# A change to a kernel

A Trainium2 kernel in Tile for eight cores. Each change is traced through the code before it is run; then its result is given, and at the end why.

## The inputs

From the reference program:

~~~python
kernel_name = 'mk_seq_preln_d1_jaxref_r4_0068f0'
~~~

The reference program's inputs, by name, type and shape, before any split over the cores:

~~~text
L0_attn_x_in: bfloat16 [4, 2048, 256]
L0_attn_W_in: bfloat16 [256, 512]
L0_attn_W_x: bfloat16 [256, 288]
L0_attn_W_dt: bfloat16 [256, 256]
L0_attn_b_dt: bfloat16 [256]
L0_attn_A_log: bfloat16 [256, 16]
L0_attn_D_param: bfloat16 [256]
L0_attn_W_out: bfloat16 [256, 256]
L0_attn_ln_g: bfloat16 [256]
L0_attn_ln_b: bfloat16 [256]
L0_ffn_W_r: bfloat16 [256, 256]
L0_ffn_W_k: bfloat16 [256, 256]
L0_ffn_W_v: bfloat16 [256, 256]
L0_ffn_mu_r: bfloat16 [256]
L0_ffn_mu_k: bfloat16 [256]
~~~

## The kernel

This version passes the check below. Lines that stand in the diff are not repeated here, as marked.

~~~python
from contextlib import ExitStack
import numpy as np
from concourse import bass, mybir
from concourse.libnrt import (
    PhysicalAddress,
    get_dma_mask_from_physical,
    logical_to_physical_core_id,
)
F32 = mybir.dt.float32
BF = mybir.dt.bfloat16
AF = mybir.ActivationFunctionType
OP = mybir.AluOpType
B, L, D, N = 4, 2048, 256, 16
EPS = 1e-5
CH = [256, 512, 512, 512, 256]
NCH = len(CH)
ST = [sum(CH[:k]) for k in range(NCH)]
TM = max(CH)
HM = TM // 2
def input_shard_spec():
    return {
        "L0_attn_x_in": (("core_a", "core_b"), None, None),
        "L0_attn_W_dt": (None, "hbm"),
        "L0_attn_b_dt": ("hbm",),
        "L0_attn_A_log": ("hbm", None),
        "L0_attn_D_param": ("hbm",),
    }
def _routes(arm):
    rank = arm.logical % 8
    first = arm.logical - rank
    out = {}
    for r in range(8):
        ph = logical_to_physical_core_id(first + r, arm.node_id_4 & 1, trn_type="TRN2")
        out[r] = (PhysicalAddress.from_phys(ph), get_dma_mask_from_physical(arm.pa.phys, ph))
    return rank, out
def _pick(mask, n):
    m, k = 0, 0
    for e in range(16):
        if mask >> e & 1 and k < n:
            m |= 1 << e
            k += 1
    return m
def kernel(tc, ins, outs):
    nc = tc.nc
    x = ins["L0_attn_x_in"][0]
    W_in, W_x, W_dt = ins["L0_attn_W_in"], ins["L0_attn_W_x"], ins["L0_attn_W_dt"]
    out = outs[0]
    ident_np = np.eye(128, dtype=np.float32)
    mask_np = (np.arange(128)[:, None] % 32 == np.arange(32)[None, :]).astype(np.float32)
    mask_np = np.repeat(mask_np, N, axis=1)
    consts = nc.inline_tensor(np.concatenate([ident_np, mask_np], 1).astype(mybir.dt.np(BF)), name="c_ident")
# ... lines 52 to 60 stand in the diff
        PSH = es.enter_context(tc.psum_pool(name="psh", bufs=2))
        PST = es.enter_context(tc.psum_pool(name="pst", bufs=2))
        DR = es.enter_context(tc.tile_pool(name="dr", bufs=2, space=bass.MemoryType.DRAM))
        mm = nc.tensor.matmul
        V_, S_, G_ = nc.vector, nc.scalar, nc.gpsimd
        xt = P1.tile([128, L // 128, D], BF, name="xt")
        def load_x(a, b):
            nc.sync.dma_start(out=xt[:, a // 128:b // 128, :], in_=x[a:b, :].rearrange("(t p) d -> p t d", p=128))
        wx_n = P1.tile([128, 2, 288], BF, name="wx_n")
        win_n = P1.tile([128, 2, 256], BF, name="win_n")
        wdt = P1.tile([128, 2, 128], BF, name="wdt")
        wxo = P1.tile([128, 2, 128], BF, name="wxo")
        wzo = P1.tile([128, 2, 128], BF, name="wzo")
        bdt = P1.tile([128, 1], BF, name="bdt")
        alog = P1.tile([128, N], BF, name="alog")
# ... lines 76 to 91 stand in the diff
        mu = P1.tile([128, 2, 2], BF, name="mu")
        gb = P1.tile([128, 2, 256], BF, name="gb")
        gcol = P1.tile([128, 2], BF, name="gcol")
        xo = P1.tile([128, L // 256, D], BF, name="xo")
        wout_n = P1.tile([128, 2, 256], BF, name="wout_n")
        for nm in ("W_r", "W_k", "W_v"):
            wn[nm] = P1.tile([128, 2, 256], BF, name=f"n_{nm}")
        def late_loads():
            nc.sync.dma_start(out=wout_n[:], in_=ins["L0_attn_W_out"][:, :].rearrange("(c p) e -> p c e", p=128))
            nc.sync.dma_start(out=gb[:, 0, :], in_=ins["L0_attn_ln_g"][:].partition_broadcast(128))
            nc.sync.dma_start(out=gb[:, 1, :], in_=ins["L0_attn_ln_b"][:].partition_broadcast(128))
            nc.sync.dma_start(out=gcol[:], in_=ins["L0_attn_ln_g"][:].rearrange("(c p) -> p c", p=128))
            for nm in ("W_k", "W_r", "W_v"):
                nc.sync.dma_start(out=wn[nm][:], in_=ins["L0_ffn_" + nm][:, :].rearrange("(c p) e -> p c e", p=128))
            nc.sync.dma_start(out=mu[:, 0, :], in_=ins["L0_ffn_mu_r"][:].rearrange("(c p) -> p c", p=128))
            nc.sync.dma_start(out=mu[:, 1, :], in_=ins["L0_ffn_mu_k"][:].rearrange("(c p) -> p c", p=128))
            load_x(ST[2], L)
            for k in range(NCH):
                h = CH[k] // 2
                nc.sync.dma_start(out=xo[:, ST[k] // 256:(ST[k] + CH[k]) // 256, :], in_=x[bass.ds(dd * h + ST[k], h), :].rearrange("(t p) d -> p t d", p=128))
        hT = P1.tile([128, 2, L], BF, name="hT")
        yg = P1.tile([128, L], BF, name="yg")
        dl = P1.tile([128, L], F32, name="dl")
        uTz = []
        for i in range(2):
            t = P1.tile([128, 4, TM // 128, 128], BF, name=f"uTz{i}")
            V_.memset(t[:], 0.0)
            uTz.append(t)
        G = [P1.tile([128, 2, CH[k] // 2], BF, name=f"G{k}") for k in range(NCH)]
        HA = [P1.tile([128, 2], BF, name=f"HA{k}") for k in range(NCH)]
        G_.memset(HA[0][:], 0.0)
        OUTT = nc.dram_tensor("OUTT", [4 * L + 4 * TM, D], BF)
        OUT = [OUTT[4 * ST[k]:4 * (ST[k] + CH[k]), :].rearrange("(r t p) d -> r t p d", r=8, p=128) for k in range(NCH)]
        mh = P1.tile([128, TM // 128], F32, name="mh")
        V_.memset(mh[:], -0.5)
        def rstd(dst, var, nt, name):
            ve = P2.tile([128, TM // 128], F32, name="ve_" + name, tag="ve")
            V_.tensor_scalar(ve[:, 0:nt], var, EPS, None, op0=OP.add)
            G_.tensor_tensor(out=dst, in0=ve[:, 0:nt], in1=mh[:, 0:nt], op=OP.pow)
        def tp4(src, name):
            ps = PSH.tile([128, 2, 256], BF, name="ps_" + name, tag="h")
            for cc in range(2):
                for rc in range(2):
                    nc.tensor.transpose(ps[:, cc, rc * 128:(rc + 1) * 128], src[:, rc, cc * 128:(cc + 1) * 128], ident)
            return ps
        wxT = P1.tile([128, 2, 256], BF, name="wxT")
        winT = P1.tile([128, 2, 256], BF, name="winT")
        V = P1.tile([128, 2, 160], BF, name="V")
        Fw = P1.tile([128, 2, 160], BF, name="Fw")
# ... lines 141 to 203 stand in the diff
            nc.sync.dma_start(out=OUTT[4 * L:4 * L + 4 * TM, :].rearrange("(p q) d -> p q d", p=128), in_=zer[:, None, :].to_broadcast([128, nz, 256]))
            yield
        hd = {k: {} for k in range(NCH)}
        def headA(k):
            T = CH[k]
            nt, l0 = T // 128, ST[k]
# ... lines 210 to 253 stand in the diff
            nc.sync.dma_start(out=cdr[:, 0:T], in_=csb[:, 0:T])
            Cb = []
            for q in range(4):
                cq = PC.tile([128, 4, TM], BF, name=f"Cb{k}_{q}", tag="Cb")
# ... lines 258 to 285 stand in the diff
                if j % 2:
# ... lines 287 to 335 stand in the diff
                rank, rt = _routes(arm)
                for r in (rank, rank ^ 1):
                    pa, mk = rt[r]
                    off = ST[k] + (r % 2) * h
                    cc.remote_dma(G[k][:, rank % 2, :], yg[:, off:off + h], remote_sem=sem, pid=pa.pnc, routing_id=pa.rid, dma_engine_mask=mk)
            cc.wait_inc(sem, 32, acquire=[G[k][:]])
        def halo_exchange(cc, k, hl, sems):
            for arm in tc.SwitchCoreId([mybir.EngineType.Pool], n=256):
                rank, rt = _routes(arm)
                to = k + rank % 2
                if to < NCH:
                    pa, mk = rt[rank ^ 1]
                    cc.remote_dma(HA[to][:], hl[:], remote_sem=sems[to], pid=pa.pnc, routing_id=pa.rid, dma_engine_mask=mk)
                if rank % 2 or k:
                    cc.wait_inc(sems[k], 16, acquire=[HA[k][:]])
        def gather(cc, k, o, sem):
            for arm in tc.SwitchCoreId([mybir.EngineType.Pool], n=256):
                rank, rt = _routes(arm)
                pa, mk = rt[0]
                m = _pick(mk, 8)
                cc.remote_dma(OUT[k][rank].rearrange("t p d -> p t d"), o, remote_sem=sem, pid=pa.pnc, routing_id=pa.rid, dma_engine_mask=m)
                if rank == 0:
                    cc.wait_inc(sem, 64, acquire=[OUT[k]])
        def store(k):
            a, n = 4 * ST[k], 4 * CH[k]
# ... lines 361 to 377 stand in the diff
            mv2 = P2.tile([128, NM, 2], F32, name=f"tm2{k}", tag="tm2")
            rs2 = P2.tile([128, NM], F32, name=f"tr2{k}", tag="tr2")
            nm2 = P2.tile([128, NM], F32, name=f"tn2{k}", tag="tn2")
# ... lines 381 to 419 stand in the diff
                for c in range(2):
# ... lines 421 to 486 stand in the diff
~~~

## The check

Each version is built for the chip and then run in the instruction-level simulator with its race detector on. The run must end, and the outputs must be finite and agree with the reference within bounds. A version can fail by a data race, a semaphore race, a deadlock, NaN or inf, wrong values, a read of memory that it has not written, or a refusal by the build. The simulator fills memory that was never written with NaN and refuses most reads of bytes that still belong to an earlier tile. Tile gives a tile its slot at its first write; tiles of one tag take their slots in the order in which the code first writes them, while other ready work may be reordered; a deadlock over slots is found when the kernel is built.

## Change 1, to the kernel above

~~~diff
--- before.py
+++ after.py
@@ -52,9 +52,10 @@
     pid = nc.sync.partition_id()
     dd = pid % 2
     with ExitStack() as es:
+        es.enter_context(tc.manual_schedule())
         P1 = es.enter_context(tc.sbuf_pool(name="p1", bufs=1))
         P2 = es.enter_context(tc.sbuf_pool(name="p2", bufs=2))
-        P3 = es.enter_context(tc.sbuf_pool(name="p3", bufs=3))
+        P3 = es.enter_context(tc.sbuf_pool(name="p3", bufs=4))
         PC = es.enter_context(tc.sbuf_pool(name="pc", bufs=6))
         PSB = es.enter_context(tc.psum_pool(name="psb", bufs=2))
         PSY = es.enter_context(tc.psum_pool(name="psy", bufs=2))
@@ -76,16 +77,16 @@
         cst = P1.tile([128, 128 + 32 * N], BF, name="cst")
         dbc = P1.tile([128, 128], BF, name="dbc")
         nc.scalar.dma_start(out=wx_n[:], in_=W_x[:, :].rearrange("(c p) e -> p c e", p=128))
+        nc.gpsimd.dma_start(out=cst[:], in_=consts[:, :])
         load_x(0, CH[0])
-        nc.gpsimd.dma_start(out=cst[:], in_=consts[:, :])
         nc.sync.dma_start(out=win_n[:], in_=W_in[:, 0:256].rearrange("(c p) e -> p c e", p=128))
         nc.sync.dma_start(out=wdt[:], in_=W_dt[:, :].rearrange("(c p) e -> p c e", p=128))
+        nc.sync.dma_start(out=bdt[:], in_=ins["L0_attn_b_dt"][:].rearrange("(p o) -> p o", o=1))
         nc.sync.dma_start(out=wxo[:], in_=W_in[:, bass.ds(dd * 128, 128)].rearrange("(c p) e -> p c e", p=128))
         nc.sync.dma_start(out=alog[:], in_=ins["L0_attn_A_log"][:, :])
-        nc.sync.dma_start(out=bdt[:], in_=ins["L0_attn_b_dt"][:].rearrange("(p o) -> p o", o=1))
+        nc.sync.dma_start(out=dbc[:], in_=ins["L0_attn_D_param"][:].partition_broadcast(128))
+        load_x(CH[0], ST[2])
         nc.sync.dma_start(out=wzo[:], in_=W_in[:, bass.ds(dd * 128 + 256, 128)].rearrange("(c p) e -> p c e", p=128))
-        load_x(CH[0], ST[2])
-        nc.sync.dma_start(out=dbc[:], in_=ins["L0_attn_D_param"][:].partition_broadcast(128))
         ident = cst[:, 0:128]
         mask = cst[:, 128:128 + 32 * N].rearrange("p (l n) -> p l n", n=N)
         wn = {}
@@ -141,63 +142,45 @@
         wxD = P1.tile([128, 2, 128], BF, name="wxD")
         Aneg = P1.tile([128, N], F32, name="Aneg")
         bdtf = P1.tile([128, 1], F32, name="bdtf")
-        def prep():
-            V_.tensor_copy(out=wxT[:], in_=tp4(wx_n, "wxT")[:])
-            S_.copy(out=winT[:], in_=tp4(win_n, "winT")[:])
-            vps = PSH.tile([128, 2, 128], F32, name="vps", tag="h")
-            for mc in range(2):
-                for kc in range(2):
-                    mm(vps[:, mc, :], lhsT=wxT[:, kc, mc * 128:(mc + 1) * 128], rhs=wdt[:, kc, :], start=kc == 0, stop=kc == 1)
-            V_.tensor_copy(out=V[:, :, 0:128], in_=vps[:])
-            G_.tensor_copy(out=V[:, :, 128:160], in_=wx_n[:, :, 256:288])
-            fps = PSH.tile([128, 2, 160], F32, name="fps", tag="h")
-            for mc in range(2):
-                for kc in range(2):
-                    mm(fps[:, mc, :], lhsT=winT[:, kc, mc * 128:(mc + 1) * 128], rhs=V[:, kc, :], start=kc == 0, stop=kc == 1)
-            V_.tensor_copy(out=Fw[:], in_=fps[:])
-            G_.tensor_copy(out=bdtf[:], in_=bdt[:])
-            S_.activation(out=Aneg[:], in_=alog[:], func=AF.Exp)
-            G_.tensor_scalar(Aneg[:], Aneg[:], -1.0, None, op0=OP.mult)
-            G_.tensor_tensor(out=wxD[:], in0=wxo[:], in1=dbc[:, None, :].to_broadcast([128, 2, 128]), op=OP.mult)
-        Wt = {}
+        muf = P1.tile([128, 2, 2], F32, name="muf")
+        mo = P1.tile([128, 2, 2], F32, name="mo")
+        gcf = P1.tile([128, 2], F32, name="gcf")
+        wst = P1.tile([128, 2, 6], F32, name="wst")
+        wmv = P1.tile([128, 2, 2], F32, name="wmv")
+        wo = P1.tile([128, 2, 256], BF, name="wo")
+        wog = P1.tile([128, 2, 256], BF, name="wog")
+        Dg = P1.tile([128, 2, 128], BF, name="Dg")
+        RA = P1.tile([128, 2, 256], BF, name="RA")
+        RB = P1.tile([128, 2, 256], BF, name="RB")
+        KA = P1.tile([128, 2, 256], BF, name="KA")
+        KB = P1.tile([128, 2, 256], BF, name="KB")
+        WV = P1.tile([128, 2, 256], BF, name="WV")
         def tail_prep():
-            late_loads()
-            yield
-            muf = P1.tile([128, 2, 2], F32, name="muf")
             G_.tensor_copy(out=muf[:], in_=mu[:])
-            mo = P1.tile([128, 2, 2], F32, name="mo")
             G_.tensor_scalar(mo[:], muf[:], -1.0, 1.0, op0=OP.mult, op1=OP.add)
-            gcf = P1.tile([128, 2], F32, name="gcf")
             G_.tensor_copy(out=gcf[:], in_=gcol[:])
             yield
-            wst = P1.tile([128, 2, 6], F32, name="wst")
-            wmv = P1.tile([128, 2, 2], F32, name="wmv")
             for c in range(2):
                 V_.bn_stats(out=wst[:, c, :], in_=wout_n[:, c, :])
                 V_.bn_aggr(out=wmv[:, c, :], in_=wst[:, c, :])
-            wo = P1.tile([128, 2, 256], BF, name="wo")
+                yield
             for c in range(2):
                 V_.tensor_scalar(wo[:, c, :], wout_n[:, c, :], wmv[:, c, 0:1], 0.5, op0=OP.subtract, op1=OP.mult)
-            wog = P1.tile([128, 2, 256], BF, name="wog")
-            G_.tensor_tensor(out=wog[:], in0=wo[:], in1=gb[:, 0:1, :].to_broadcast([128, 2, 256]), op=OP.mult)
-            Dg = P1.tile([128, 2, 128], BF, name="Dg")
+            yield
             for c in range(2):
+                G_.tensor_tensor(out=wog[:, c, :], in0=wo[:, c, :], in1=gb[:, 0, :], op=OP.mult)
                 G_.tensor_scalar(Dg[:, c, :], ident, gcf[:, c:c + 1], None, op0=OP.mult)
-            Wt.update(o=wo, og=wog, Dg=Dg)
-            yield
-            for i, nm in enumerate(("W_r", "W_k")):
+                yield
+            for i, (nm, a, b) in enumerate((("W_r", RA, RB), ("W_k", KA, KB))):
                 ps = tp4(wn[nm], nm)
-                a = P1.tile([128, 2, 256], BF, name=f"A_{nm}")
-                b = P1.tile([128, 2, 256], BF, name=f"B_{nm}")
+                yield
                 for kc in range(2):
                     V_.tensor_scalar(a[:, kc, :], ps[:, kc, :], muf[:, i, kc:kc + 1], None, op0=OP.mult)
                     S_.activation(out=b[:, kc, :], in_=ps[:, kc, :], func=AF.Copy, scale=mo[:, i, kc:kc + 1])
-                Wt[nm] = (a, b)
-                yield
+                    yield
             ps = tp4(wn["W_v"], "W_v")
-            v = P1.tile([128, 2, 256], BF, name="T_v")
-            V_.tensor_scalar(v[:], ps[:], 0.5, None, op0=OP.mult)
-            Wt["v"] = v
+            yield
+            V_.tensor_scalar(WV[:], ps[:], 0.5, None, op0=OP.mult)
             zer = P1.tile([128, 256], BF, name="zer")
             G_.memset(zer[:], 0.0)
             nz = 4 * TM // 128
@@ -210,44 +193,53 @@
             t0 = l0 // 128
             st = P2.tile([128, TM // 128, 6], F32, name=f"st{k}", tag="st")
             mv = P2.tile([128, TM // 128, 2], F32, name=f"mv{k}", tag="mv")
+            rs = P2.tile([128, TM // 128], F32, name=f"rs{k}", tag="rs")
+            nm = P2.tile([128, TM // 128], F32, name=f"nm{k}", tag="nm")
             for t in range(nt):
                 V_.bn_stats(out=st[:, t, :], in_=xt[:, t0 + t, :])
                 V_.bn_aggr(out=mv[:, t, :], in_=st[:, t, :])
-                yield
-            rs = P2.tile([128, TM // 128], F32, name=f"rs{k}", tag="rs")
+                if t % 2:
+                    yield
             rstd(rs[:, 0:nt], mv[:, 0:nt, 1], nt, f"a{k}")
-            nm = P2.tile([128, TM // 128], F32, name=f"nm{k}", tag="nm")
+            yield
             V_.scalar_tensor_tensor(nm[:, 0:nt], mv[:, 0:nt, 0], -1.0, rs[:, 0:nt], op0=OP.mult, op1=OP.mult)
             yield
             h = P2.tile([128, TM // 128, D], BF, name=f"h{k}", tag="h")
             tps = PSH.tile([128, 2, TM], BF, name=f"tps{k}", tag="h")
             for t in range(nt):
                 S_.activation(out=h[:, t, :], in_=xt[:, t0 + t, :], func=AF.Identity, scale=rs[:, t:t + 1], bias=nm[:, t:t + 1])
-                for c in range(2):
-                    nc.tensor.transpose(tps[:, c, t * 128:(t + 1) * 128], h[:, t, c * 128:(c + 1) * 128], ident)
-                yield
+                if t % 2:
+                    yield
+                if t % 2:
+                    for t2 in (t - 1, t):
+                        for c in range(2):
+                            nc.tensor.transpose(tps[:, c, t2 * 128:(t2 + 1) * 128], h[:, t2, c * 128:(c + 1) * 128], ident)
+            yield
             S_.copy(out=hT[:, 0, l0:l0 + T], in_=tps[:, 0, 0:T])
             V_.tensor_copy(out=hT[:, 1, l0:l0 + T], in_=tps[:, 1, 0:T])
-            ho = P2.tile([128, 2, HM], BF, name=f"ho{k}", tag="ho", bufs=3)
-            nc.sync.dma_start(out=ho[:, :, 0:T // 2], in_=hT[:, :, bass.ds(dd * (T // 2) + l0, T // 2)])
-            hd[k]["ho"] = ho
             yield
         def proj(ps, w, sl):
             for c in range(2):
                 mm(ps, lhsT=w(c), rhs=hT[:, c, sl], start=c == 0, stop=c == 1)
         def delta(ks):
-            for k in ks:
-                T, l0 = CH[k], ST[k]
-                sl = slice(l0, l0 + T)
-                dps = PSH.tile([128, TM], F32, name=f"dps{k}", tag="h")
-                proj(dps[:, 0:T], lambda c: Fw[:, c, 0:128], sl)
-                S_.activation(out=dl[:, sl], in_=dps[:, 0:T], func=AF.Softplus, bias=bdtf[:])
+            prev = None
+            for k in list(ks) + [None]:
+                if k is not None:
+                    T, l0 = CH[k], ST[k]
+                    dps = PSH.tile([128, TM], F32, name=f"dps{k}", tag="h")
+                    proj(dps[:, 0:T], lambda c: Fw[:, c, 0:128], slice(l0, l0 + T))
+                if prev is not None:
+                    p, ps = prev
+                    S_.activation(out=dl[:, ST[p]:ST[p] + CH[p]], in_=ps[:, 0:CH[p]], func=AF.Softplus, bias=bdtf[:])
+                prev = (k, dps)
+                if k is not None:
+                    yield
             yield
         def cpath(k):
             T, l0 = CH[k], ST[k]
-            sl = slice(l0, l0 + T)
             cps = PSH.tile([16, TM], F32, name=f"cps{k}", tag="h")
-            proj(cps[:, 0:T], lambda c: Fw[:, c, 144:160], sl)
+            proj(cps[:, 0:T], lambda c: Fw[:, c, 144:160], slice(l0, l0 + T))
+            yield
             csb = P2.tile([16, TM], BF, name=f"csb{k}", tag="csb")
             S_.copy(out=csb[:, 0:T], in_=cps[:, 0:T])
             cdr = DR.tile([16, TM], BF, name=f"cdr{k}", tag="cdr")
@@ -258,28 +250,39 @@
                 nc.sync.dma_start(out=cq[:, :, 0:T], in_=cdr[q * 4:(q + 1) * 4, 0:T].partition_broadcast(128))
                 Cb.append(cq)
             hd[k]["Cb"] = Cb
-            yield
-        def headB(k):
+            ho = P2.tile([128, 2, HM], BF, name=f"ho{k}", tag="ho", bufs=3)
+            nc.sync.dma_start(out=ho[:, :, 0:T // 2], in_=hT[:, :, bass.ds(dd * (T // 2) + l0, T // 2)])
+            hd[k]["ho"] = ho
+            yield
+        def bpath(k):
+            T = CH[k]
+            nt, l0 = T // 128, ST[k]
+            bps = PSH.tile([128, TM // 128, N], F32, name=f"bps{k}", tag="h")
+            for t in range(nt):
+                for c in range(2):
+                    mm(bps[:, t, :], lhsT=hT[:, c, l0 + t * 128:l0 + (t + 1) * 128], rhs=Fw[:, c, 128:144], start=c == 0, stop=c == 1)
+            yield
+            bsb = P2.tile([128, TM // 128, N], BF, name=f"bsb{k}", tag="bsb")
+            S_.copy(out=bsb[:, 0:nt], in_=bps[:, 0:nt])
+            yield
+            Dm = P2.tile([128, TM // 128, 32, N], BF, name=f"Dm{k}", tag="Dm")
+            V_.tensor_tensor(out=Dm[:, 0:nt], in0=mask[:, None].to_broadcast([128, nt, 32, N]), in1=bsb[:, 0:nt, None, :].to_broadcast([128, nt, 32, N]), op=OP.mult)
+            hd[k].update(Dm=Dm)
+            yield
+        def upath(k):
             T = CH[k]
             nt, l0 = T // 128, ST[k]
             sl = slice(l0, l0 + T)
-            bps = PSH.tile([128, TM // 128, N], F32, name=f"bps{k}", tag="h")
-            for t in range(nt):
-                for c in range(2):
-                    mm(bps[:, t, :], lhsT=hT[:, c, l0 + t * 128:l0 + (t + 1) * 128], rhs=Fw[:, c, 128:144], start=c == 0, stop=c == 1)
-            bsb = P2.tile([128, TM // 128, N], BF, name=f"bsb{k}", tag="bsb")
-            S_.copy(out=bsb[:, 0:nt], in_=bps[:, 0:nt])
-            Dm = P2.tile([128, TM // 128, 32, N], BF, name=f"Dm{k}", tag="Dm")
-            V_.tensor_tensor(out=Dm[:, 0:nt], in0=mask[:, None].to_broadcast([128, nt, 32, N]), in1=bsb[:, 0:nt, None, :].to_broadcast([128, nt, 32, N]), op=OP.mult)
-            yield
             xps = PSH.tile([128, TM], F32, name=f"xps{k}", tag="h")
             proj(xps[:, 0:T], lambda c: wxo[:, c, :], sl)
+            yield
             u = P2.tile([128, TM], BF, name=f"u{k}", tag="u")
             V_.tensor_tensor(out=u[:, 0:T], in0=dl[:, sl], in1=xps[:, 0:T], op=OP.mult)
             yield
             ups = PSH.tile([128, TM // 128, 128], BF, name=f"ups{k}", tag="h")
             for t in range(nt):
                 nc.tensor.transpose(ups[:, t, :], u[:, t * 128:(t + 1) * 128], ident)
+            yield
             uz = uTz[k % 2]
             for j in range(4):
                 r = slice(32 * j, 32 * j + 32)
@@ -287,49 +290,67 @@
                     S_.copy(out=uz[r, j, 0:nt], in_=ups[r, 0:nt])
                 else:
                     V_.tensor_copy(out=uz[r, j, 0:nt], in_=ups[r, 0:nt])
-            hd[k].update(Dm=Dm, uz=uz)
+                if j == 1:
+                    yield
+            hd[k].update(uz=uz)
             yield
         def zpath(k):
             T, l0 = CH[k], ST[k]
-            sl = slice(l0, l0 + T)
             zps = PSH.tile([128, TM], F32, name=f"zps{k}", tag="h")
-            proj(zps[:, 0:T], lambda c: wzo[:, c, :], sl)
+            proj(zps[:, 0:T], lambda c: wzo[:, c, :], slice(l0, l0 + T))
+            yield
             zt = P2.tile([128, TM], BF, name=f"zt{k}", tag="zt")
             S_.activation(out=zt[:, 0:T], in_=zps[:, 0:T], func=AF.Tanh, scale=0.5)
+            yield
             sz = P2.tile([128, TM], BF, name=f"sz{k}", tag="sz")
             V_.scalar_tensor_tensor(sz[:, 0:T], zt[:, 0:T], 1.0, zps[:, 0:T], op0=OP.add, op1=OP.mult)
             hd[k]["sz"] = sz
             yield
-        hprev = {}
-        def scan(k):
-            T = CH[k]
-            nt, l0 = T // 128, ST[k]
-            sl = slice(l0, l0 + T)
+        STEPS = [(k, n) for k in range(NCH) for n in range(N)]
+        dAs, bps_, hss, hcs, yps_ = {}, {}, {}, {}, {}
+        def s_exp(s):
+            k, n = STEPS[s]
+            T, l0 = CH[k], ST[k]
+            dA = P3.tile([128, TM], F32, name=f"dA{k}_{n}", tag="dA")
+            S_.activation(out=dA[:, 0:T], in_=dl[:, l0:l0 + T], func=AF.Exp, scale=Aneg[:, n:n + 1])
+            dAs[s] = dA
+        def s_b(s):
+            k, n = STEPS[s]
             H = hd[k]
-            yps = PSY.tile([128, TM], F32, name=f"yps{k}", tag="y")
-            for c in range(2):
-                mm(yps[:, 0:T], lhsT=wxD[:, c, :], rhs=hT[:, c, sl], start=c == 0, stop=False)
-            for n in range(N):
-                dA = P3.tile([128, TM], F32, name=f"dA{k}_{n}", tag="dA")
-                S_.activation(out=dA[:, 0:T], in_=dl[:, sl], func=AF.Exp, scale=Aneg[:, n:n + 1])
-                bp = PSB.tile([128, TM], F32, name=f"bp{k}_{n}", tag="b")
-                for t in range(nt):
-                    for j in range(4):
-                        o = t * 128 + j * 32
-                        mm(bp[:, o:o + 32], lhsT=H["uz"][:, j, t, :], rhs=H["Dm"][:, t, :, n], start=True, stop=True)
-                if n % 2 == 0:
-                    hs = P2.tile([128, 2, TM], BF, name=f"hs{k}_{n}", tag=f"hs{n // 2}")
-                init = 0.0 if k == 0 else hprev[n]
-                V_.tensor_tensor_scan(hs[:, n % 2, 0:T], dA[:, 0:T], bp[:, 0:T], init, op0=OP.mult, op1=OP.add)
-                hprev[n] = hs[:, n % 2, T - 1:T]
-                if n % 2 == 1:
-                    hc = P3.tile([128, 2, TM], BF, name=f"hc{k}_{n}", tag="hc")
-                    G_.tensor_tensor(out=hc[:, :, 0:T], in0=hs[:, :, 0:T], in1=H["Cb"][n // 4][:, n % 4 - 1:n % 4 + 1, 0:T], op=OP.mult)
-                    for i in range(2):
-                        mm(yps[:, 0:T], lhsT=ident, rhs=hc[:, i, 0:T], start=False, stop=(n == N - 1 and i == 1))
-                yield
-            V_.tensor_tensor(out=yg[:, sl], in0=yps[:, 0:T], in1=H["sz"][:, 0:T], op=OP.mult)
-            yield
+            bp = PSB.tile([128, TM], F32, name=f"bp{k}_{n}", tag="b")
+            for t in range(CH[k] // 128):
+                for j in range(4):
+                    o = t * 128 + j * 32
+                    mm(bp[:, o:o + 32], lhsT=H["uz"][:, j, t, :], rhs=H["Dm"][:, t, :, n], start=True, stop=True)
+            bps_[s] = bp
+        def s_scan(s):
+            k, n = STEPS[s]
+            T = CH[k]
+            if n % 2 == 0:
+                hss[s // 2] = P2.tile([128, 2, TM], BF, name=f"hs{k}_{n}", tag=f"hs{n // 2}")
+            hs = hss[s // 2]
+            init = 0.0 if k == 0 else hss[(s - N) // 2][:, n % 2, CH[k - 1] - 1:CH[k - 1]]
+            V_.tensor_tensor_scan(hs[:, n % 2, 0:T], dAs.pop(s)[:, 0:T], bps_.pop(s)[:, 0:T], init, op0=OP.mult, op1=OP.add)
+        def s_cmul(p):
+            k, n = STEPS[2 * p]
+            T = CH[k]
+            hc = P3.tile([128, 2, TM], BF, name=f"hc{k}_{n}", tag="hc", bufs=3)
+            G_.tensor_tensor(out=hc[:, :, 0:T], in0=hss[p][:, :, 0:T], in1=hd[k]["Cb"][n // 4][:, n % 4:n % 4 + 2, 0:T], op=OP.mult)
+            hcs[p] = hc
+        def s_yacc(p):
+            k, n = STEPS[2 * p]
+            T = CH[k]
+            if n == 0:
+                yps = PSY.tile([128, TM], F32, name=f"yps{k}", tag="y")
+                for c in range(2):
+                    mm(yps[:, 0:T], lhsT=wxD[:, c, :], rhs=hT[:, c, ST[k]:ST[k] + T], start=c == 0, stop=False)
+                yps_[k] = yps
+            hc = hcs.pop(p)
+            for i in range(2):
+                mm(yps_[k][:, 0:T], lhsT=ident, rhs=hc[:, i, 0:T], start=False, stop=(n == N - 2 and i == 1))
+        def s_yg(k):
+            T = CH[k]
+            V_.tensor_tensor(out=yg[:, ST[k]:ST[k] + T], in0=yps_.pop(k)[:, 0:T], in1=hd[k]["sz"][:, 0:T], op=OP.mult)
         def pair_exchange(cc, k, sem):
             h = CH[k] // 2
             for arm in tc.SwitchCoreId([mybir.EngineType.Pool], n=256):
@@ -361,17 +382,12 @@
             off = ((pid + 7) // 8) * (4 * L - a) + a
             nc.sync.dma_start(out=out[:, ST[k]:ST[k] + CH[k], :], in_=OUTT[bass.ds(off, n), :].rearrange("(b q) d -> b q d", b=B))
         def tail(cc, k):
-            H = hd[k]
             HT = CH[k] // 2
             nt = HT // 128
             NM = HM // 128
-            ho = H["ho"]
-            wo, wog, Dg, (RA, RB), (KA, KB), WV = Wt["o"], Wt["og"], Wt["Dg"], Wt["W_r"], Wt["W_k"], Wt["v"]
+            ho = hd[k]["ho"]
+            Gk = G[k]
             xb = P2.tile([128, NM, D], F32, name=f"xb{k}", tag="xb")
-            x0 = ST[k] // 256
-            G_.tensor_tensor(out=xb[:, 0:nt], in0=xo[:, x0:x0 + nt, :], in1=gb[:, 1:2, :].to_broadcast([128, nt, 256]), op=OP.add)
-            yield
-            Gk = G[k]
             var = P2.tile([128, NM], F32, name=f"va{k}", tag="va")
             rs = P2.tile([128, NM], F32, name=f"tr{k}", tag="tr")
             st2 = P2.tile([128, NM, 6], F32, name=f"ts2{k}", tag="ts2")
@@ -381,39 +397,53 @@
             x1 = P2.tile([128, NM, D], F32, name=f"x1{k}", tag="x1")
             sq = P2.tile([128, D], BF, name=f"sq{k}", tag="sq")
             h2 = P2.tile([128, NM, D], BF, name=f"h2{k}", tag="h2")
+            hl = P2.tile([128, 2], BF, name=f"hl{k}", tag="hl")
+            h2T = P2.tile([128, 2, HM + 1], BF, name=f"h2T{k}", tag="h2T")
+            kr = P2.tile([128, 2, HM], BF, name=f"kr{k}", tag="kr")
+            kq = P2.tile([128, 2, HM], BF, name=f"kq{k}", tag="kq")
+            tr = P2.tile([128, NM, D], F32, name=f"trr{k}", tag="trr")
+            of = P2.tile([128, NM, D], F32, name=f"of{k}", tag="of")
+            o = P2.tile([128, NM, D], BF, name=f"o{k}", tag="o")
+            x0 = ST[k] // 256
+            G_.tensor_tensor(out=xb[:, 0:nt], in0=xo[:, x0:x0 + nt, :], in1=gb[:, 1:2, :].to_broadcast([128, nt, 256]), op=OP.add)
             rv = PST.tile([128, NM, D], F32, name=f"rv{k}", tag="t")
             rg = PST.tile([128, NM, D], F32, name=f"rg{k}", tag="t")
-            for t in range(nt):
-                cs = slice(t * 128, (t + 1) * 128)
-                for ps, w, dg in ((rv, wo, None), (rg, wog, Dg)):
+            for ps, w, dg in ((rv, wo, None), (rg, wog, Dg)):
+                for t in range(nt):
+                    cs = slice(t * 128, (t + 1) * 128)
                     for e in range(2):
                         mm(ps[:, t, :], lhsT=Gk[:, e, cs], rhs=w[:, e, :], start=e == 0, stop=False)
                     for c in range(2):
                         mm(ps[:, t, c * 128:(c + 1) * 128], lhsT=ho[:, c, cs], rhs=ident if dg is None else dg[:, c, :], start=False, stop=c == 1)
+            yield
+            for t in range(nt):
                 S_.activation(out=sq[:], in_=rv[:, t, :], func=AF.Square, scale=1.0 / 16.0, accum_out=var[:, t:t + 1])
             yield
             rstd(rs[:, 0:nt], var[:, 0:nt], nt, f"b{k}")
+            yield
             for t in range(nt):
                 V_.scalar_tensor_tensor(x1[:, t, :], rg[:, t, :], rs[:, t:t + 1], xb[:, t, :], op0=OP.mult, op1=OP.add)
                 V_.bn_stats(out=st2[:, t, :], in_=x1[:, t, :])
                 V_.bn_aggr(out=mv2[:, t, :], in_=st2[:, t, :])
+                if t == nt - 1:
+                    rstd(rs2[:, 0:nt], mv2[:, 0:nt, 1], nt, f"c{k}")
                 yield
-            rstd(rs2[:, 0:nt], mv2[:, 0:nt, 1], nt, f"c{k}")
             V_.scalar_tensor_tensor(nm2[:, 0:nt], mv2[:, 0:nt, 0], -1.0, rs2[:, 0:nt], op0=OP.mult, op1=OP.mult)
+            for t in range(nt):
+                S_.activation(out=h2[:, t, :], in_=x1[:, t, :], func=AF.Identity, scale=rs2[:, t:t + 1], bias=nm2[:, t:t + 1])
+            yield
             hps = PST.tile([128, 2, HM], BF, name=f"hps{k}", tag="t")
             for t in range(nt):
-                S_.activation(out=h2[:, t, :], in_=x1[:, t, :], func=AF.Identity, scale=rs2[:, t:t + 1], bias=nm2[:, t:t + 1])
                 for c in range(2):
                     nc.tensor.transpose(hps[:, c, t * 128:(t + 1) * 128], h2[:, t, c * 128:(c + 1) * 128], ident)
             yield
-            hl = P2.tile([128, 2], BF, name=f"hl{k}", tag="hl")
             S_.copy(out=hl[:], in_=hps[:, :, HT - 1])
-            h2T = P2.tile([128, 2, HM + 1], BF, name=f"h2T{k}", tag="h2T")
             S_.copy(out=h2T[:, :, 1:HT + 1], in_=hps[:, :, 0:HT])
             halo_exchange(cc, k, hl, cc.sems[2 * NCH:])
+            yield
+            yield
             G_.tensor_copy(out=h2T[:, :, 0], in_=HA[k][:])
-            for _ in range(4):
-                yield
+            yield
             kps = PST.tile([128, 2, HM], F32, name=f"kps{k}", tag="t")
             for m in range(2):
                 ms = slice(m * 128, (m + 1) * 128)
@@ -421,66 +451,130 @@
                     mm(kps[:, m, 0:HT], lhsT=KA[:, c, ms], rhs=h2T[:, c, 1:HT + 1], start=c == 0, stop=False)
                 for c in range(2):
                     mm(kps[:, m, 0:HT], lhsT=KB[:, c, ms], rhs=h2T[:, c, 0:HT], start=False, stop=c == 1)
-            kr = P2.tile([128, 2, HM], BF, name=f"kr{k}", tag="kr")
+            rr = PST.tile([128, NM, D], F32, name=f"rr{k}", tag="t")
+            for t in range(nt):
+                for c in range(2):
+                    mm(rr[:, t, :], lhsT=h2T[:, c, 1 + t * 128:129 + t * 128], rhs=RA[:, c, :], start=c == 0, stop=False)
+                for c in range(2):
+                    mm(rr[:, t, :], lhsT=h2T[:, c, t * 128:128 + t * 128], rhs=RB[:, c, :], start=False, stop=c == 1)
+            yield
             S_.activation(out=kr[:, :, 0:HT], in_=kps[:, :, 0:HT], func=AF.Relu)
-            kq = P2.tile([128, 2, HM], BF, name=f"kq{k}", tag="kq")
+            yield
             V_.tensor_tensor(out=kq[:, :, 0:HT], in0=kr[:, :, 0:HT], in1=kr[:, :, 0:HT], op=OP.mult)
-            yield
-            rr = PST.tile([128, NM, D], F32, name=f"rr{k}", tag="t")
-            for t in range(nt):
-                for c in range(2):
-                    mm(rr[:, t, :], lhsT=h2T[:, c, 1 + t * 128:129 + t * 128], rhs=RA[:, c, :], start=c == 0, stop=False)
-                for c in range(2):
-                    mm(rr[:, t, :], lhsT=h2T[:, c, t * 128:128 + t * 128], rhs=RB[:, c, :], start=False, stop=c == 1)
-            tr = P2.tile([128, NM, D], F32, name=f"trr{k}", tag="trr")
             S_.activation(out=tr[:, 0:nt], in_=rr[:, 0:nt], func=AF.Tanh, scale=0.5)
             yield
             vv = PST.tile([128, NM, D], F32, name=f"vv{k}", tag="t")
             for t in range(nt):
                 for m in range(2):
                     mm(vv[:, t, :], lhsT=kq[:, m, t * 128:(t + 1) * 128], rhs=WV[:, m, :], start=m == 0, stop=m == 1)
-            of = P2.tile([128, NM, D], F32, name=f"of{k}", tag="of")
+            yield
             V_.scalar_tensor_tensor(of[:, 0:nt], tr[:, 0:nt], 1.0, vv[:, 0:nt], op0=OP.add, op1=OP.mult)
-            o = P2.tile([128, NM, D], BF, name=f"o{k}", tag="o")
+            yield
             G_.tensor_tensor(out=o[:, 0:nt], in0=of[:, 0:nt], in1=x1[:, 0:nt, :], op=OP.add)
-            yield
             gather(cc, k, o[:, 0:nt, :], cc.sems[NCH + k])
             yield
-        def drain(*gens):
-            for g in gens:
-                for _ in g:
-                    pass
-        def chain(gs):
+        def start():
+            dum = P1.tile([128, 1], F32, name="dum")
+            S_.activation(out=dum[:], in_=mh[:, 0:1], func=AF.Softplus)
+            A = headA(0)
+            next(A), next(A)
+            xps_w = tp4(wx_n, "wxT")
+            V_.tensor_copy(out=wxT[:], in_=xps_w[:])
+            next(A)
+            wps = tp4(win_n, "winT")
+            S_.copy(out=winT[:], in_=wps[:])
+            vps = PSH.tile([128, 2, 128], F32, name="vps", tag="h")
+            for mc in range(2):
+                for kc in range(2):
+                    mm(vps[:, mc, :], lhsT=wxT[:, kc, mc * 128:(mc + 1) * 128], rhs=wdt[:, kc, :], start=kc == 0, stop=kc == 1)
+            G_.tensor_copy(out=V[:, :, 128:160], in_=wx_n[:, :, 256:288])
+            V_.tensor_copy(out=V[:, :, 0:128], in_=vps[:])
+            G_.tensor_copy(out=bdtf[:], in_=bdt[:])
+            next(A), next(A)
+            fps = PSH.tile([128, 2, 160], F32, name="fps", tag="h")
+            for mc in range(2):
+                for kc in range(2):
+                    mm(fps[:, mc, :], lhsT=winT[:, kc, mc * 128:(mc + 1) * 128], rhs=V[:, kc, :], start=kc == 0, stop=kc == 1)
+            V_.tensor_copy(out=Fw[:], in_=fps[:])
+            for _ in A:
+                pass
+            for _ in delta([0]):
+                pass
+            S_.activation(out=Aneg[:], in_=alog[:], func=AF.Exp)
+            G_.tensor_scalar(Aneg[:], Aneg[:], -1.0, None, op0=OP.mult)
+            for _ in cpath(0):
+                pass
+            late_loads()
+            U, Bp = upath(0), bpath(0)
+            next(U), next(Bp), next(U), next(Bp), next(U)
+            s_exp(0)
+            for _ in U:
+                pass
+            s_exp(1)
+            for _ in Bp:
+                pass
+            s_b(0)
+            G_.tensor_tensor(out=wxD[:], in0=wxo[:], in1=dbc[:, None, :].to_broadcast([128, 2, 128]), op=OP.mult)
+        def chain(*gs):
             for g in gs:
                 yield from g
+        def par(*gs):
+            gs = list(gs)
+            while gs:
+                gs = [g for g in gs if next(g, StopIteration) is not StopIteration]
+                yield
         with tc.collective(
             replica_groups=[list(range(8))],
             shared_outs=[g[:] for g in G] + [g[:] for g in HA] + [OUTT[:, :]],
             sems=3 * NCH,
         ) as cc:
-            prep()
-            drain(headA(0), delta([0]), cpath(0), headB(0))
-            sides = {
-                0: lambda: [zpath(0), headA(1), delta([1]), cpath(1), headB(1), zpath(1), tail_prep(), headA(2)],
-                1: lambda: [headA(3), headA(4), delta([2, 3, 4]), cpath(2), headB(2), zpath(2), tail(cc, 0)],
-                2: lambda: [cpath(3), headB(3), zpath(3), tail(cc, 1)],
-                3: lambda: [cpath(4), headB(4), zpath(4), tail(cc, 2)],
-                4: lambda: [tail(cc, 3)],
-            }
-            rate = {0: 2, 1: 2, 2: 1, 3: 1, 4: 1}
-            for k in range(NCH):
-                sd = chain(sides[k]())
-                main = scan(k)
-                done_m = done_s = False
-                while not (done_m and done_s):
-                    if not done_m:
-                        done_m = next(main, StopIteration) is StopIteration
-                    for _ in range(rate[k]):
-                        if not done_s:
-                            done_s = next(sd, StopIteration) is StopIteration
-                pair_exchange(cc, k, cc.sems[k])
-                if k >= 2:
-                    store(k - 2)
-            drain(tail(cc, NCH - 1))
+            start()
+            def first(k):
+                return k * N
+            streams = [
+                [0, 1, lambda: zpath(0)],
+                [0, 2, lambda: chain(headA(1), par(delta([1]), cpath(1), bpath(1)), upath(1), zpath(1))],
+                [4, 1, lambda: tail_prep()],
+                [first(1), 3, lambda: chain(headA(2), headA(3), headA(4), delta([2, 3, 4]), par(cpath(2), bpath(2)), upath(2), zpath(2))],
+                [first(2), 1, lambda: chain(par(cpath(3), bpath(3)), upath(3), zpath(3))],
+                [first(3), 1, lambda: chain(par(cpath(4), bpath(4)), upath(4), zpath(4))],
+            ]
+            LAG_C, LAG_Y, LAG_G, LAG_T = 1, 3, 4, 8
+            for k in range(NCH - 1):
+                streams.append([first(k + 1) - 1 + LAG_T, 1, lambda k=k: tail(cc, k)])
+            live = []
+            S = len(STEPS)
+            s = 0
+            while s < S + LAG_T or live:
+                if s + 2 < S:
+                    s_exp(s + 2)
+                if s + 1 < S:
+                    s_b(s + 1)
+                if s < S:
+                    s_scan(s)
+                q = s - LAG_C
+                if 0 <= q < S and q % 2 == 1:
+                    s_cmul(q // 2)
+                q = s - LAG_Y
+                if 0 <= q < S and q % 2 == 1:
+                    s_yacc(q // 2)
+                q = s - LAG_G
+                if 0 <= q < S and STEPS[q][1] == N - 1:
+                    k = STEPS[q][0]
+                    s_yg(k)
+                    pair_exchange(cc, k, cc.sems[k])
+                    if k >= 2:
+                        store(k - 2)
+                for st_ in streams:
+                    if st_[0] == s:
+                        live.append((st_[1], st_[2]()))
+                for e in list(live):
+                    for _ in range(e[0]):
+                        if next(e[1], StopIteration) is StopIteration:
+                            live.remove(e)
+                            break
+                s += 1
+            for _ in tail(cc, NCH - 1):
+                pass
             store(NCH - 2)
             store(NCH - 1)
~~~

### Trace

1. The diff, hunk by hunk.
 - Pools: `tc.manual_schedule()` is entered; `P3` goes from 3 to 4 buffers, with `hc` kept at 3.
 - Loads: `bdt`, `dbc`, `wzo`, `load_x` change order on their queue.
 - `prep` goes into `start()`; `tail_prep` writes `RA..WV` tiles that are made outside it; `late_loads` is called in `start()`.
 - `headA`'s yields are placed anew and `delta`, `cpath`, `bpath`, `upath`, `zpath` are cut by more yields (tag `h`, 2 PSUM slots); `ho` moves into `cpath`.
 - `scan` is split into `s_exp`, `s_b`, `s_scan`, `s_cmul`, `s_yacc`, `s_yg` (tags `dA`, `b`, `hs*`, `hc`, `y`).
 - `tail` is cut finer (tag `t`, 2 slots); the driver is a loop over 80 steps with streams.

2. Start, tag `h`. Is any third tile opened while two are held? `headA(0)` has nt=2; its first two nexts open none. `wxT` opens and is copied, `winT` the same, `vps` the same. The fifth next of `A` writes `tps`; `fps` opens beside it and is read by `V_.tensor_copy(out=Fw[:], in_=fps[:])`. Then `tps` is read, `dps0` and `cps0` follow singly, and `xps`/`bps` are a pair, both read before `ups`. At most two are open. `Fw` is written before `delta([0])` reads it, and `Aneg` before `s_exp(0)`.

3. Main loop slots. At step s the order is `s_exp(s+2)`, `s_b(s+1)`, `s_scan(s)`. `dA` holds s, s+1, s+2: three of four. `bp` holds s and s+1: two of two, the older one popped by the scan at s. `hc` p is made at s=2p+2 and accumulated at 2p+4, after `s_cmul(p+1)`: two of three. `hs{n//2}` needs chunks k and k-1: two.

4. Is each chunk's input written before its first read in code order? For chunk 1, `s_exp(16)` runs at s=14, `s_b(16)` at s=15, the first `s_cmul` at s=18. Stream 1 starts at s=0 with two nexts a step: `headA(1)` has 8 yields (s=0..3), the `par` has 4 rounds (s=4,5), `upath` has 5 (to s=8), `zpath` ends at s=9. Chunk 2: 8+8+6 yields of heads, 4 of delta, 4 of `par`, 5 of `upath`; the 35th next at three a step from s=16 falls at s=27, against `s_b(32)` at s=31. Chunk 3 from s=32 ends `upath` at s=40, needed at 47; chunk 4 at s=56, needed at 63. All inputs come first.

5. `uTz[k % 2]` reuse: `upath(2)` writes at about s=27; chunk 0's last `s_b(15)` is at s=14. `upath(3)` writes near s=39, chunk 1's last is at s=30. `Dm` with 2 buffers follows the same margins.

6. Tag `h` in the streams. `zps0` is read out at s=2. At s=4 round 1 of `par(delta([1]), cpath(1), bpath(1))` writes `dps1`, `cps1` and `bps1` before any is read: three tiles, two slots. Does this lock? The PE queue stops at the first `bps1` matmul. Its slot is freed by the Softplus that reads `dps1`, which round 2 issues on ScalarE. In ScalarE order that Softplus comes after `s_exp(6)` of the same step, whose `dA` slot was freed by the scan of step 2, and before the `csb` and `bsb` copies. It needs only `dps1` matmuls, already ahead of the stall on PE, and `bdtf`. No cycle runs through the engine queues; only an allocator bound to one total order would refuse it, which the lines do not show.

7. Tag `Cb`, 6 slots, four tiles a chunk. `cpath(1)` in round 2 at s=4: q=0,1 take free slots; q=2 needs `Cb0_0`, last read by `s_cmul(1)` at s=4, earlier; q=3 needs `Cb0_1`, last read by `s_cmul(3)` at s=8. The sync queue waits there. Does GpSimd need anything behind it on sync before s=8? Its work is `s_cmul(2)`, `s_cmul(3)` and the `mu`/`gcol`/`gb` operations, whose loads `late_loads` queued earlier. `ho1` sits behind but is read only at s=39. `cpath(3)` waits likewise until s=40 and `cpath(4)` until s=56; `store(0)` at s=51 queues behind, and no GpSimd step waits for it. These waits end.

8. Other `h` users: `tail_prep` starts at s=4 and opens its tiles at s=10, 13 and 16, after stream 1 ended; the W_v tile is read at s=17, where stream 3's first transposes (sixth next) come after. The three-part `delta` holds two. Later `par` calls hold two.

9. Tail, tag `t`. `rv`+`rg`; `rv` is read at step 2, `rg` by step 5; `hps` at 7, read at 8; `kps`+`rr` at 11, read at 12 and 14; `vv` at 15, read at 16. With nt=2 there are 17 steps, so `tail(1)` runs s=39..55 and `tail(2)` starts at s=55, when `vv` has been read. At most two open. `rv` fills one 2 KiB bank; the Trainium skill on PSUM says a first matmul clears the written bits of the whole bank, and the loops finish t=0 before t=1 starts, so no partial sum is lost. `yps` stops at n=14, i=1, the true last.

10. Cross-core order. `s_yg(0)` and `pair_exchange` are at s=19; `tail(0)` reads `G[0]` from s=23 after `wait_inc`. `halo_exchange` for k waits on what the partner sent in tail k or k-1, in the same order on all cores. `gather(0)` at s=38 precedes `store(0)` at 51, `gather(1)` at 55 precedes `store(1)` at 67, and `gather(2)` at 71 precedes `store(2)` at 83. The zero fill is at s=17. Semaphores and counts are unchanged.

11. Operands: `wog` per c multiplies two [128,256] SBUF operands on GpSimd, legal; `wo` is written at least one yield earlier. GpSimd reads no PSUM: `V[:, :, 128:160]` comes from `wx_n`. `dum` reads `mh`, written by its memset. Space grows by 2 KiB for `dA` plus `dum`, which is small.

12. Weighing: no unwritten read, race or wrong index was found. The riskiest new access is `bps1`'s first write at s=4, closed by the Softplus on ScalarE that does not depend on the stalled PE work; the `Cb` waits close the same way. The residual risk is a slot deadlock at build if the manual order were total rather than per engine. Forecast: a pass.

Verdict before the run: it passes the check (chance of passing: 62 in 100).

### Result

The version deadlocked.

~~~text
concourse.bass_interp.DeadlockException: Deadlock detected!
Tile Cb4_3_4043 (needed by I-4044, InstDMACopy from kernel.py::250) is waiting for a slot of tag 'Cb' of pool 'pc' (bufs=6); all of that tag's slots are held by Cb3_1_2226, Cb3_2_2228, Cb3_3_2230, Cb4_0_4037, Cb4_1_4039, Cb4_2_4041.
If the tiles on a line above must be live at the same time, raise bufs= for their tag or give some of them another tag.
Core 0, ins I-4046, InstDMACopy from kernel.py::254 deadlocked waiting for instruction I-4044, InstDMACopy from kernel.py::250 to start in instruction I-4046
Core 0, ins I-4612, InstDMACopy from kernel.py::383 deadlocked waiting for instruction I-4046, InstDMACopy from kernel.py::254 to start in instruction I-4612
Core 0, ins I-4700, BassTileSwitchBlock from kernel.py::373 deadlocked waiting for instruction I-4612, InstDMACopy from kernel.py::383 to complete in instruction I-4700
Core 0, ins I-5031, InstTensorTensor from kernel.py::408 deadlocked waiting for instruction I-4700, BassTileSwitchBlock from kernel.py::373 to start in instruction I-5031
Core 0, ins I-5072, InstTensorTensor from kernel.py::338 deadlocked waiting for instruction I-5031, InstTensorTensor from kernel.py::408 to start in instruction I-5072
Core 0, ins I-5104, InstTensorTensor from kernel.py::131 deadlocked waiting for instruction I-5072, InstTensorTensor from kernel.py::338 to start in instruction I-5104
Core 0, ins I-5127, InstTensorTensor from kernel.py::338 deadlocked waiting for instruction I-5072, InstTensorTensor from kernel.py::338 to start in instruction I-5127
Core 0, ins I-5127, InstTensorTensor from kernel.py::338 deadlocked waiting for instruction I-5104, InstTensorTensor from kernel.py::131 to start in instruction I-5127
Core 0, ins I-5128, InstMatmult from kernel.py::350 deadlocked waiting for instruction I-5072, InstTensorTensor from kernel.py::338 to complete in instruction I-5128
Core 0, ins I-5129, InstMatmult from kernel.py::350 dead
~~~

## Trying a fix

`Cb4_3` needs the slot of `Cb3_1`, last read by `s_cmul(27)` at s=56. `cpath(4)`, started at `first(3)`, issues that load at s=49. It and the `ho` load (I-4046) block the sync queue, so the OUTT read of `store(0)` (I-4612, s=51) cannot start. The `gather(1)` switch (I-4700, s=55) writes OUTT and waits for that read. GpSimd then never reaches `xb` of `tail(2)` (I-5031) or `s_cmul(27)` (I-5072), which closes the cycle. The message is cut after I-5129. Step 7 missed the wait of `gather(1)`. The chunk 4 stream's start sets it off; one repair is to queue `store(0)` first. `cpath(3)` has no store behind it before s=40. Eight `Cb` buffers would cost 8 KiB per partition; a later start costs none.

~~~diff
--- before.py
+++ after.py
@@ -538,5 +538,5 @@
                 [first(1), 3, lambda: chain(headA(2), headA(3), headA(4), delta([2, 3, 4]), par(cpath(2), bpath(2)), upath(2), zpath(2))],
                 [first(2), 1, lambda: chain(par(cpath(3), bpath(3)), upath(3), zpath(3))],
-                [first(3), 1, lambda: chain(par(cpath(4), bpath(4)), upath(4), zpath(4))],
+                [first(3) + 5, 1, lambda: chain(par(cpath(4), bpath(4)), upath(4), zpath(4))],
             ]
             LAG_C, LAG_Y, LAG_G, LAG_T = 1, 3, 4, 8
~~~

The `Cb4` loads are now issued at s=54, behind `store(0)` of s=51, so `gather(1)` at s=55 can proceed and `s_cmul(27)` frees the slot at s=56. The new risk is lateness: four `par` rounds fill s=53 to 56 and `upath(4)` ends at s=61, before `s_b(64)` at s=63; `Cb4_0` is first read at s=66. No buffer is added. Tag `h` still holds two tiles. A race or wrong value hidden by the deadlock remains possible, but a pass is likelier. Chance of passing: 82 in 100.

The patched version passed the check.

The pass confirms that queuing `store(0)` ahead of the chunk 4 loads cures the deadlock; the patched version was not run on a chip. It gives up five steps of chunk 4's early start. `bufs=8` for `PC` is another place to mend, which this try did not test. Both texts of the try put `gather(1)` at s=55; counting the yields of `tail(1)` gives s=54, in which the `Cb4` loads are also issued, still behind `store(0)`.

## Why change 1 failed

The rule that the message shows under `tc.manual_schedule()`: an instruction cannot start before the earlier one on its queue. `gather(1)` waits for `store(0)` likely because `off`, built from `pid`, is known only at run time, so the read may touch `OUT[1]`, although core 0's chunk 0 rows end at 1024. Before the change, in code order, `gather(1)`, in `sides[2]`, came before `store(0)`, and `store(0)` before `cpath(4)`.

On a chip. The build stops while the instructions are being ordered, so no program exists and nothing reaches a chip.

The trace in hindsight. Step 7 rightly found that `cpath(4)` waits until s=56 and that `store(0)` queues behind it. It then wrote "no GpSimd step waits for it" and "These waits end" without testing `gather`. Step 10 compares each gather only with the store of its own chunk. It never asks whether `gather(1)` writes a tensor that `store(0)` reads through the run-time offset `off = ((pid + 7) // 8) * (4 * L - a) + a`.

Step 12 repeats the false closing for `Cb`, and calls the first write of `bps1` the riskiest new access, a place that the patched version leaves unchanged. The step counts in 4 and 7 recount correctly. Step 9 counts one step too many: no yield stands between the `kq` multiply and the Tanh into `tr`, so `vv` is written at step 14 and read at 15, and with nt=2 `gather` is in the sixteenth step. The gathers that step 10 puts at 38, 55 and 71 are therefore at 37, 54 and 70, which leaves the order of gathers and stores as it was.

To carry over. When loads are moved earlier under a manual order and one waits for a pool slot, list everything queued behind it on that engine. Check whether the engine that must free the slot waits for any of it, counting a DRAM access at a run-time offset as possibly touching the whole tensor.
